# Selective state-space scan followed by a top-2 mixture-of-experts layer

A Trainium2 kernel in raw Bass, and a series of changes to it. Each change is traced through the code, then its result is given.

The kernel runs two phases on five engine programs that are ordered by hand-written semaphores. The first phase walks 52 blocks of 20 time steps as a software pipeline: in trip i, sixteen steps s serve different blocks, such as i + 3, i + 2, i and i - 2, for input normalization, convolution, step size, scan, output and router logits. Block data lives in SBUF tensors, some with two slots chosen by j % 2, and products pass through PSUM regions such as PA, PZ and YB. VV goes to DRAM as X2d and YA, and the router logits go from LGS to LGd. Two experts are chosen per token, for the early tokens at the end of the first phase; the second phase handles the rest, gathers rows by indirect DMA, adds the expert results into YA and normalizes the rows into the output.

## The inputs

The reference program's inputs, by name, type and shape:

~~~text
L0_attn_x: float32 [8, 1024, 256]
L0_attn_norm_w: float32 [256]
L0_attn_W_in: float32 [1024, 256]
L0_attn_conv_w: float32 [512, 1, 4]
L0_attn_conv_b: float32 [512]
L0_attn_W_dt: float32 [512, 512]
L0_attn_b_dt: float32 [512]
L0_attn_W_B: float32 [16, 512]
L0_attn_W_C: float32 [16, 512]
L0_attn_A_log: float32 [512, 16]
L0_attn_D_param: float32 [512]
L0_attn_W_out: float32 [256, 512]
L0_attn_residual_scale: float32 []
L0_ffn_w_router: float32 [256, 8]
L0_ffn_w1: float32 [8, 256, 1024]
L0_ffn_b1: float32 [8, 1024]
L0_ffn_w2: float32 [8, 1024, 256]
L0_ffn_b2: float32 [8, 256]
~~~

## The kernel

This version passes the check below. Parts that the changes do not touch are left out, as marked.

~~~python
import numpy as np
import concourse.bass as bass
from concourse import mybir
from contextlib import ExitStack
F32 = mybir.dt.float32
I32 = mybir.dt.int32
U32 = mybir.dt.uint32
ALU = mybir.AluOpType
ACT = mybir.ActivationFunctionType
AX = mybir.AxisListType
B, L, DM, DI, NS = 8, 1024, 256, 512, 16
E, HF, CAP = 8, 1024, 768
T = 20
NB = 52
LP = NB * T
NC = 2 * NB
NQ = 2 * NC
CH = 704
def ok(j):
    return 0 <= j < NB
class Router:
    def __init__(self, RB, IO):
# ... lines 23 to 31 left out
class Part:
    def __init__(self, rt, lo, hi):
        def tok(t):
            return t[:, 8 * lo:8 * hi]
# ... lines 36 to 42 left out
    def each(self, t):
        return t.unsqueeze(2).to_broadcast(self.shape)
def logits_less_top(eng, t, done, k):
    eng.tensor_reduce(t.top, t.lg, AX.X, ALU.max).then_inc(done, 1)
    eng.wait_ge(done, k + 1)
    eng.tensor_tensor(t.p, t.lg, t.each(t.top), ALU.subtract).then_inc(done, 1)
def probabilities(eng, t, done, k):
    eng.tensor_reduce(t.sum, t.p, AX.X, ALU.add).then_inc(done, 1)
    eng.wait_ge(done, k + 1)
    eng.reciprocal(t.sum, t.sum).then_inc(done, 1)
    eng.wait_ge(done, k + 2)
    eng.tensor_tensor(t.p, t.p, t.each(t.sum), ALU.mult).then_inc(done, 1)
def choice(eng, t, n, done, k):
    eng.wait_ge(done, k)
    eng.tensor_reduce(t.pk[n], t.p, AX.X, ALU.max).then_inc(done, 1)
    eng.wait_ge(done, k + 1)
    eng.tensor_tensor(t.vl[n], t.p, t.each(t.pk[n]), ALU.is_ge).then_inc(done, 1)
    eng.wait_ge(done, k + 2)
    eng.scalar_tensor_tensor(t.vl[n], t.vl[n], -100.0, t.io, ALU.mult, ALU.add).then_inc(done, 1)
    eng.wait_ge(done, k + 3)
    eng.tensor_reduce(t.ek[n], t.vl[n], AX.X, ALU.min).then_inc(done, 1)
    eng.wait_ge(done, k + 4)
    eng.tensor_tensor(t.oh[n], t.vl[n], t.each(t.ek[n]), ALU.is_equal).then_inc(done, 1)
    if n == 0:
        eng.wait_ge(done, k + 5)
        eng.scalar_tensor_tensor(t.p, t.oh[0], -4.0, t.p, ALU.mult, ALU.add).then_inc(done, 1)
def both_choices(eng, t, done, k):
    eng.wait_ge(done, k)
    oh0, oh1 = [t.oh[n].rearrange("p (j b) e -> p j b e", b=8) for n in range(2)]
    eng.tensor_tensor(t.mm, oh0, oh1, ALU.add).then_inc(done, 1)
EARLY = 7
def ssm_phase(nc, d, YA, X2d, LGd, Bd, Cd, RB, IOE):
    ctx = ExitStack()
    with ctx:
        def sb(name, shape, dt=F32):
            return ctx.enter_context(nc.sbuf_tensor(name, shape, dt))
        def sem(name):
            return ctx.enter_context(nc.semaphore(name))
        DA = sb("DA", [128, 4, 8, 4, 16, 11])
        H = sb("H", [128, 3, 4, CH])
        BB = sb("BB", [128, 2, 16, 4, 10])
        CB = sb("CB", [128, 2, 16, 4, 10])
        WIN = RB[:, 0:2048].rearrange("p (k n) -> p k n", k=2)
        WDT = RB[:, 2048:4096].rearrange("p (k n) -> p k n", k=4)
        WBC = sb("WBC", [128, 4, 64])
        WO = sb("WO", [128, 4, 256])
        WR = sb("WR", [128, 2, 8])
        ID = sb("ID", [128, 128])
        MEAN = sb("MEAN", [128, 128])
        CD = sb("CD", [128, 4, 4, 128])
        SM = sb("SM", [128, 96])
        AS = SM[:, 0:64].rearrange("p (a n) -> p a n", a=4)
        CW = SM[:, 64:80].rearrange("p (a k) -> p a k", a=4)
        PV = SM[:, 80:92].rearrange("p (k a) -> p k a", k=3)
        NW = SM[:, 92:94]
        SC = SM[:, 94:96]
        CST = sb("CST", [128, 4])
        XT = sb("XT", [128, 2, 2, 160])
        XN = sb("XN", [128, 2, 2, 160])
        RST = sb("RST", [128, 160])
        XB = sb("XB", [128, 4, 8, 23])
        TA = sb("TA", [128, 4, 8, 20])
        TB = sb("TB", [128, 4, 8, 20])
        XC = sb("XC", [128, 2, 4, 8, 20])
        DX = sb("DX", [128, 2, 4, 8, 21])
        DT = sb("DT", [128, 2, 4, 8, 20])
        SG = sb("SG", [128, 2, 4, 8, 21])
        Z = sb("Z", [128, 4, 8, 20])
        BS = sb("BS", [16, 2, 8, 10])
        CS = sb("CS", [64, 4, 8, 10])
        XR = sb("XR", [80, 2, 256])
        VV = sb("VV", [80, 2, 256])
        BN = sb("BN", [80, 2, 6])
        MVR = sb("MVR", [80, 2, 2])
        NM = sb("NME", [80, 2])
        SD = sb("SD", [80, 2])
        X2T = sb("X2T", [128, 4, 80])
        LGS = sb("LGS", [80, 2, 8])
        SQ = sb("SQ", [128, 4, 64])
        SN = sb("SN", [128, 2, 4])
        HALF = sb("HALF", [128, 4])
        FC = sb("FC", [128, 2, 4])
        CAR = sb("CAR", [128, 4, 64])
        PM = ctx.enter_context(nc.psum_tensor("PM", [128, 2048], F32))
        PAZ = ctx.enter_context(nc.psum_tensor("PAZ", [128, 1024], F32))
        PA, PZ = PAZ[:, 0:512], PAZ[:, 512:1024]
        BOTH = PAZ[:].rearrange("p (m n) -> p m n", m=2)[:, :, 0:320]
        YB = [ctx.enter_context(nc.psum_tensor(f"YB{i}", [128, 512], F32)) for i in range(2)]
        s_small, s_wload, s_pre, s_prea = sem("small"), sem("wload"), sem("pre"), sem("prea")
        s_xt = [sem("xt0"), sem("xt1")]
        s_bd = [sem("bd0"), sem("bd1")]
        s_cd = [sem("cd0"), sem("cd1")]
        s_bb = [sem(f"bb{n}") for n in range(2)]
        s_cb = [sem(f"cb{n}") for n in range(2)]
        s_xr, s_x2d, s_ya, s_lgd = sem("xr"), sem("x2d"), sem("ya"), sem("lgd")
        s_sq, s_ms, s_root, s_rs, s_xb, s_th, s_ex = (
            sem("sq"), sem("ms"), sem("root"), sem("rs"), sem("xb"), sem("th"), sem("ex"))
        s_bcs, s_ln, s_dth, s_tg, s_z64, s_da, s_x2t, s_hsq = (
            sem("bcs"), sem("sp"), sem("dth"), sem("tg"), sem("z64"), sem("da"), sem("x2t"), sem("hsq"))
        s_halo, s_sgh, s_dx, s_dxh, s_hc, s_slot = sem("halo"), sem("sgh"), sem("dx"), sem("dxh"), sem("hc"), sem("slot")
        s_min, s_dt, s_xn, s_pow, s_fac, s_car = (
            sem("min"), sem("dt"), sem("xn"), sem("pow"), sem("fac"), sem("car"))
        s_ve, s_sd, s_x2 = sem("ve"), sem("sd"), sem("x2")
        s_br, s_ssum, s_cv, s_gt, s_dtp = sem("br"), sem("ssum"), sem("cv"), sem("gt"), sem("dtp")
        s_nrm, s_ys, s_op, s_tr, s_lg = sem("nrm"), sem("ys"), sem("op"), sem("tr"), sem("lg")
        s_xc, s_u, s_sg, s_m1, s_ca, s_scan, s_red = (
# ... lines 149 to 152 left out
        KD = 0.5 / (0.0495 + 1e-8)
        PRE_C, PRE_CV, PRE_W, N_PRE = 9, 27, 29, 35
# ... lines 155 to 161 left out
        W_ALL = 16 * len(loads)
        def cols(c):
            return 11 if c < NC - 1 else 1 + (L - 1) % 10
        def rows(c):
            return min(10, cols(c))
        def decays(c, g):
            return DA[:, c % 4, 4 * g:4 * g + 4].rearrange("p b a n t -> p b (a n t)")[:, :, 0:64 * cols(c)]
        def U(c):
            return PM[:, 320 * (c % 2):320 * (c % 2) + 320].rearrange("p (a b t) -> p a b t", a=4, b=8)
        def DBX(u):
            return PM[:, 640 + CH * (u % 2):640 + CH * (u % 2) + CH]
        def YP(q):
            return YB[q % 2][:, 0:160]
        def NP(q):
            return YB[1 - q % 2][:, 256:384]
        def two(j):
            return 32 * (j // 2 + 1)
        def one(j):
            return 16 * (j // 2 + 1)
# ... lines 181 to 198 left out
        def wait_free(eng, users, i, k):
            for n in range(1, 3 * len(users)):
                w, m = i + (k - n) // len(users), (k - n) % len(users)
                ahead, done, value = users[m]
                if ok(w + ahead):
                    eng.wait_ge(done, value(w + ahead))
                    return
        def parts(j):
            lo, hi = max(T * j - 10, 0), min(T * j + 10, L)
            cut = min(hi, (lo // 128 + 1) * 128)
            return [(l, h, l - (T * j - 10)) for l, h in ((lo, cut), (cut, hi)) if h > l]
        def lg_done(j):
            return 16 * 8 * sum(len(parts(k)) for k in range(j))
        def lg_out(eng, j):
            eng.wait_ge(s_lgs, j + 1)
            for g in range(2):
                for b in range(4):
                    for l, h, r in parts(j):
                        eng.dma_start(LGd[l % 128:l % 128 + h - l, 8 * (l // 128) + 4 * g + b, :],
                                      LGS[20 * b + r:20 * b + r + h - l, g, :]).then_inc(s_lgd, 16)
        def sync_program(eng):
            eng.dma_start(SM[:], d["small"]).then_inc(s_small, 16)
            eng.dma_start(XT[:, 0], d["xT"][0]).then_inc(s_xt[0], 16)
            eng.dma_start(ID[:], d["ident"]).then_inc(s_small, 16)
            eng.dma_start(IOE, d["consts"][:, 448:456]).then_inc(s_el, 16)
            for i in range(-4, NB + 3):
                for s in range(16):
                    r, u = s // 4, s % 4
                    q = 4 * i + r
                    if s == 0 and ok(i + 4) and i + 4 > 0:
                        j = i + 4
                        if j >= 2:
                            eng.wait_ge(s_xn, j - 1)
                        eng.dma_start(XT[:, j % 2], d["xT"][j]).then_inc(s_xt[j % 2], 16)
                    if u == 0 and 0 <= q + 1 < NQ:
                        p = q + 1
# ... lines 235 to 241 left out
                    if u == 1 and 0 <= q + 1 < NQ:
# ... lines 243 to 245 left out
                        if p >= 2:
                            eng.wait_ge(s_hc, 4 * (p - 2) + 4)
                        eng.dma_start(CB[:, p % 2].rearrange("p n b t -> p (n b t)"),
                                      Cd[c, g].rearrange("n e -> (n e)").partition_broadcast(128)
                                      ).then_inc(s_cb[p % 2], 16)
                    if s == 1 and ok(i - 3) and i - 3 < NB - 1:
                        lg_out(eng, i - 3)
                    if s == 1 and i == NB - 1:
                        j = (128 * EARLY - 1 + 10) // T
                        eng.wait_ge(s_lgd, lg_done(j + 1))
                        eng.wait_ge(s_gt, 2 * NB)
                        eng.dma_start(early.lg, LGd[:, 0:8 * EARLY]).then_inc(s_el, 16)
                    if s == 2 and ok(i - 2):
                        j = i - 2
                        eng.wait_ge(s_x2, 2 * (j + 1))
                        for to, done in ((X2d, s_x2d), (YA, s_ya)):
                            for g in range(2):
                                for b in range(4):
                                    r0 = LP * (4 * g + b) + T * j
                                    eng.dma_start(to[r0:r0 + T, :], VV[20 * b:20 * b + 20, g, :]).then_inc(done, 16)
                    if s == 11 and ok(i + 2):
                        j = i + 2
                        q0 = (2 * j) % 4
                        for gg in range(2):
                            eng.wait_ge(s_bcs, 4 * j + 1)
                            eng.dma_start(
                                Bd[2 * j:2 * j + 2, gg].rearrange("c n e -> n c e"),
                                BS[:, :, 4 * gg:4 * gg + 4, :].rearrange("n c b t -> n c (b t)")
                            ).then_inc(s_bd[j % 2], 16)
                            eng.wait_ge(s_bcs, 4 * j + 4)
                            eng.dma_start(
                                Cd[2 * j:2 * j + 2, gg].rearrange("c n e -> n c e"),
                                CS[32:48, q0:q0 + 2, 4 * gg:4 * gg + 4, :].rearrange("n c b t -> n c (b t)")
                            ).then_inc(s_cd[j % 2], 16)
                    if s == 14 and ok(i):
                        if i > 0:
                            eng.wait_ge(s_v, i)
                        for g in range(2):
                            for b in range(4):
                                eng.dma_start(XR[20 * b:20 * b + 20, g, :],
                                              d["xp"][4 * g + b, T * i:T * i + T, :]).then_inc(s_xr, 16)
            eng.wait_ge(s_x2d, 128 * NB)
            eng.wait_ge(s_ya, 128 * NB)
            for n in range(2):
                eng.wait_ge(s_bd[n], two(NB - 2 + n))
                eng.wait_ge(s_cd[n], two(NB - 2 + n))
        def scalar_program(eng):
            for dst, src in loads:
                eng.dma_start(dst, src).then_inc(s_wload, 16)
# ... lines 295 to 300 left out
            DUE = [0, 3, 3, 10, 12, 18, 19, 27, 35, 41, 43, 50, 56, 56, 58, 64, 64]
            def exp_a(j, n):
                c = 2 * j + n // 2
                v = decays(c, n % 2).rearrange("p b (a t) -> p b a t", t=cols(c))[:, :, :, 1:cols(c)]
                eng.activation(v, v, ACT.Exp, scale=16.0).then_inc(s_da, 1)
            def last_tanh(n0, n1):
                j, c = NB - 1, NC - 1
                k = cols(c)
                for n in range(n0, n1):
                    a, m = n // 16, n % 16
                    eng.activation(
                        DA[:, c % 4].rearrange("p b a n t -> p b (a n t)")[:, :, 0:64 * k].rearrange(
                            "p b (a n t) -> p b a n t", a=4, n=16)[:, :, a, m, 1:k],
                        DT[:, j % 2, a, :, 10:9 + k], ACT.Tanh, scale=AS[:, a, m:m + 1]).then_inc(s_z64, 1)
            for i in range(-4, NB + 3):
                for s in range(16):
                    q = 4 * i + s // 4
                    if s % 4 == 0 and 1 <= q <= NQ - 2:
                        eng.wait_ge(s_scan, 4 * q)
                        if q >= 2:
                            eng.wait_ge(s_nrm, q - 1)
                        eng.activation(SQ[:], H[:, (q - 1) % 3].rearrange(
                            "p u (a t) -> p u a t", t=11)[:, :, :, 10], ACT.Square).then_inc(s_hsq, 1)
                    if s == 0 and ok(i + 3):
                        j = i + 3
                        eng.wait_ge(s_xt[j % 2], one(j))
                        if ok(i):
                            eng.wait_ge(s_sg, i + 1)
                        elif ok(i + 1):
                            eng.wait_ge(s_xc, i + 2)
                        eng.activation(TB[:, 0:2].rearrange("p a b t -> p a (b t)"), XT[:, j % 2],
                                       ACT.Square).then_inc(s_sq, 1)
                    if s == 1 and ok(i + 3):
                        j = i + 3
                        eng.wait_ge(s_ssum, j + 1)
                        if ok(i + 2):
                            eng.wait_ge(s_br, 2 * j - 1)
                        if j > 0:
                            eng.wait_ge(s_xn, j)
                        eng.activation(RST[:], PA[:, 320:480], ACT.Copy).then_inc(s_ms, 1)
                    if s == 1 and ok(i + 2):
                        j = i + 2
                        eng.wait_ge(s_br, 2 * j + 2)
                        if j > 0:
                            eng.wait_ge(s_halo, j)
                        eng.activation(XB[:, :, :, 3:23].rearrange("p (m a) b t -> p m (a b) t", m=2),
                                       BOTH.rearrange("p m (n t) -> p m n t", t=20), ACT.Copy).then_inc(s_xb, 1)
                    if s == 5 and ok(i + 2):
                        j = i + 2
                        eng.wait_ge(s_cv, 2 * (j + 1))
                        if ok(i + 3):
                            eng.wait_ge(s_ssum, j + 2)
                        eng.activation(TB[:].rearrange("p (m a) b t -> p m (a b t)", m=2), BOTH, ACT.Tanh).then_inc(s_th, 1)
                    if s in (1, 3, 5) and 0 < i < NB - 1:
                        exp_a(i, (s + 1) // 2)
                    if i == 0 and s == 1:
                        exp_a(0, 3)
                    if i == NB - 1 and s < 8:
# ... lines 359 to 361 left out
                        if s == 7:
                            eng.wait_ge(s_z64, 64 * (NB + 1))
                            exp_a(i, 2)
                            exp_a(i, 3)
                    if s == 9 and ok(i + 2):
                        j = i + 2
                        if j > 0:
                            eng.wait_ge(s_dt, j)
                        for n, (p, m) in enumerate(((PA, 1), (PZ, 0))):
                            eng.wait_ge(s_dtp, 2 * j + n + 1)
# ... lines 372 to 377 left out
                        if j >= 1:
                            eng.wait_ge(s_bd[(j - 1) % 2], two(j - 1))
                        eng.activation(BS[:], pv[0:16], ACT.Copy).then_inc(s_bcs, 1)
                        if j >= 2:
                            eng.wait_ge(s_cd[j % 2], two(j - 2))
                        eng.activation(CS[32:48, q0:q0 + 2, :, 1:10], pv[32:48, :, :, 0:9],
                                       ACT.Copy).then_inc(s_bcs, 1)
                        eng.activation(CS[32:48, q0 + 1, :, 0:1], pv[32:48, 0, :, 9:10],
                                       ACT.Copy).then_inc(s_bcs, 1)
                        if j >= 1:
                            eng.wait_ge(s_cd[(j - 1) % 2], two(j - 1))
                        eng.activation(CS[32:48, (q0 + 2) % 4, :, 0:1], pv[32:48, 1, :, 9:10],
                                       ACT.Copy).then_inc(s_bcs, 1)
                    if s == 11 and ok(i - 2):
                        j = i - 2
# ... lines 393 to 395 left out
                        eng.activation(X2T[:].rearrange("p a b -> p (a b)"), PA[:, 0:320],
                                       ACT.Copy).then_inc(s_x2t, 1)
                    if s == 12:
                        if ok(i + 2):
                            j = i + 2
                            eng.wait_ge(s_min, j + 1)
                            eng.activation(TA[:], TA[:], ACT.Ln, bias=CST[:, 3:4]).then_inc(s_ln, 1)
                        if ok(i + 3):
                            j = i + 3
                            eng.wait_ge(s_ms, j + 1)
                            eng.activation(RST[:], RST[:], ACT.Ln, bias=CST[:, 0:1]).then_inc(s_root, 1)
                        if ok(i + 2):
                            j = i + 2
                            eng.wait_ge(s_ln, j + 1)
                            eng.activation(TA[:], TA[:], ACT.Tanh, bias=CST[:, 2:3], scale=KD).then_inc(s_dth, 1)
                        if ok(i + 3):
                            j = i + 3
                            eng.wait_ge(s_root, j + 1)
                            eng.activation(RST[:], RST[:], ACT.Exp, scale=-0.5).then_inc(s_rs, 1)
                    if s == 14 and ok(i + 1):
                        j = i + 1
                        eng.wait_ge(s_gt, 2 * (j + 1))
                        if ok(i + 2):
                            eng.wait_ge(s_xc, j + 2)
                        eng.activation(TB[:].rearrange("p (m a) b t -> p m (a b t)", m=2), BOTH, ACT.Tanh,
                                       scale=0.5).then_inc(s_tg, 1)
                    if ok(i + 1):
                        j = i + 1
                        c0 = (2 * j) % 4
                        for n in range(DUE[s], DUE[s + 1]):
                            a, m = n // 16, n % 16
                            if n == 0:
                                eng.wait_ge(s_dt, j + 1)
                                if j == 0:
                                    eng.wait_ge(s_pre, N_PRE)
# ... lines 431 to 433 left out
                            eng.activation(
                                DA[:, c0 + k0:c0 + k1, :, a, m, 1:11].rearrange("p c b t -> p b c t"),
                                DT[:, j % 2, a].rearrange("p b (c t) -> p b c t", c=2)[:, :, k0:k1], ACT.Tanh,
                                scale=AS[:, a, m:m + 1]).then_inc(s_z64, 1)
                    if s == 15 and ok(i + 1):
                        eng.wait_ge(s_z64, 64 * (i + 2))
                        exp_a(i + 1, 0 if i >= 0 else 2)
                    if s == 6 and i == NB:
                        eng.wait_ge(s_er, 2)
                        eng.activation(early.p, early.p, ACT.Exp).then_inc(s_ee, 1)
            lg_out(eng, NB - 1)
            eng.wait_ge(s_lgd, lg_done(NB))
        def vector_program(eng):
            eng.memset(MEAN[:], 1.0 / 256).then_inc(s_pre, 1)
            eng.memset(HALF[:], -0.5).then_inc(s_pre, 1)
            for col, val in enumerate((1e-6, 1e-5, -0.0505 * KD, 1.0)):
                eng.memset(CST[:, col:col + 1], val).then_inc(s_pre, 1)
            eng.memset(CS[:], 0.0).then_inc(s_pre, 1)
            eng.memset(XB[:, :, :, 0:3], 0.0).then_inc(s_pre, 1)
            eng.memset(SG[:, 0, :, :, 0:1], 0.0).then_inc(s_pre, 1)
# ... lines 454 to 472 left out
            def vw(t):
                return t.rearrange("p a b t -> p b a t")
            def dt_x(c):
                j, t = c // 2, slice(10 * (c % 2), 10 * (c % 2) + 10)
                eng.wait_ge(s_dt, j + 1)
                eng.wait_ge(s_xc, j + 1)
                if c >= 2:
                    eng.wait_ge(s_m1, 8 * (c - 1))
# ... lines 481 to 508 left out
            def scan(q, u):
# ... lines 510 to 512 left out
                if u == 0:
                    if q >= 2:
                        eng.wait_ge(s_da, q - 1)
                    if c == NC - 1:
                        eng.wait_ge(s_slot, 1)
                    if q >= 3:
                        eng.wait_ge(s_ys, 3 * (q - 2))
# ... lines 520 to 522 left out
            def norm_sum(q):
                eng.wait_ge(s_nrm, q + 1)
                if q >= 2:
                    eng.wait_ge(s_pow, q - 1)
                eng.tensor_reduce(SN[:, q % 2], NP(q).rearrange("p (u a) -> p u a", u=4), AX.X,
                                  ALU.add).then_inc(s_red, 1)
            def z_out(q):
# ... lines 530 to 535 left out
                if q % 4 == 0 and j > 0:
                    eng.wait_ge(s_op, j)
                    eng.wait_ge(s_sgh, j)
                eng.wait_ge(s_sg, j + 1)
                eng.tensor_tensor(o, yv, vw(SG[:, j % 2, :, 4 * g:4 * g + 4, 10 * cc:10 * cc + k]),
                                  ALU.mult).then_inc(s_z, 1)
            for i in range(-4, NB + 3):
                live = ok(i)
                for s in range(16):
                    r, u = s // 4, s % 4
                    q = 4 * i + r
                    if s == 6 and ok(i + 2):
                        j = i + 2
                        eng.wait_ge(s_th, j + 1)
                        if j >= 2:
                            eng.wait_ge(s_dtp, 2 * (j - 1))
                            eng.wait_ge(s_dx, j - 1)
                        eng.scalar_tensor_tensor(
                            XC[:, j % 2].rearrange("p (m a) b t -> p m (a b t)", m=2),
                            TB[:].rearrange("p (m a) b t -> p m (a b t)", m=2), 1.0, BOTH,
                            ALU.add, ALU.mult).then_inc(s_xc, 1)
                    if live and u % 2 == 0:
                        mult(q, u)
# ... lines 559 to 570 left out
                    if s == 6 and i == NB:
                        eng.wait_ge(s_el, 32)
                        eng.wait_ge(s_dtp, 2 * NB)
                        logits_less_top(eng, early, s_er, 0)
                        eng.wait_ge(s_ee, 1)
# ... lines 576 to 578 left out
                    if s == 14 and i == NB:
                        choice(eng, early, 1, s_er, 11)
                        both_choices(eng, early, s_er, 16)
                    if s == 13 and ok(i - 1):
                        j = i - 1
                        eng.wait_ge(s_op, j + 1)
                        eng.wait_ge(s_xr, 128 * (j + 1))
                        if j > 0:
                            eng.wait_ge(s_x2d, 128 * j)
                            eng.wait_ge(s_ya, 128 * j)
                            eng.wait_ge(s_tr, j)
                        eng.scalar_tensor_tensor(
                            VV[:].rearrange("p a b -> p (a b)"), XR[:].rearrange("p a b -> p (a b)"), 2.0,
                            PZ[0:80, :], ALU.mult, ALU.add).then_inc(s_v, 1)
                        eng.wait_ge(s_v, j + 1)
                        for g in range(2):
                            eng.bn_stats(BN[:, g], VV[:, g]).then_inc(s_bn, 1)
                        eng.wait_ge(s_bn, 2 * (j + 1))
                        if j > 0:
# ... lines 598 to 600 left out
                    if s == 15 and ok(i + 1):
                        j = i + 1
                        eng.wait_ge(s_tg, j + 1)
                        if j >= 2:
                            eng.wait_ge(s_z, 4 * (j - 1))
                        eng.scalar_tensor_tensor(
                            SG[:, j % 2, :, :, 1:21].rearrange("p (m a) b t -> p m (a b) t", m=2),
                            TB[:].rearrange("p (m a) b t -> p m (a b) t", m=2), 1.0,
                            BOTH.rearrange("p m (n t) -> p m n t", t=20), ALU.add, ALU.mult).then_inc(s_sg, 1)
                    if s == 15 and ok(i - 2):
                        j = i - 2
                        eng.wait_ge(s_lg, j + 1)
                        if j > 0:
                            eng.wait_ge(s_lgd, lg_done(j))
                        eng.tensor_copy(LGS[:].rearrange("p a b -> p (a b)"), PA[0:80, 320:336]).then_inc(s_lgs, 1)
        def gpsimd_program(eng):
            eng.wait_ge(s_pre, PRE_CV)
            for i in range(-4, NB + 3):
                live = ok(i)
                for s in range(16):
                    r, u = s // 4, s % 4
                    q = 4 * i + r
                    if s == 5 and ok(i + 1):
                        j = i + 1
                        if j >= 2:
                            eng.wait_ge(s_ys, 12 * (j - 2) + 10)
                        eng.wait_ge(s_xc, j + 1)
                        eng.tensor_tensor(DX[:, j % 2, :, :, 1:21], XC[:, j % 2],
                                          PV[:, 2, :].unsqueeze(2).unsqueeze(3).to_broadcast([128, 4, 8, 20]),
                                          ALU.mult).then_inc(s_dx, 1)
                        if j > 0:
                            eng.tensor_copy(DX[:, j % 2, :, :, 0:1], DX[:, 1 - j % 2, :, :, 20:21]).then_inc(s_dxh, 1)
                    if s == 8 and ok(i + 2) and ok(i + 3):
                        j = i + 2
                        eng.wait_ge(s_cv, 2 * (j + 1))
                        eng.tensor_copy(XB[:, :, :, 0:3], XB[:, :, :, 20:23]).then_inc(s_halo, 1)
                    if s == 14 and ok(i - 1):
                        j = i - 1
                        eng.wait_ge(s_mv, 2 * (j + 1))
                        eng.tensor_scalar(NM[:], MVR[:, :, 0], -1.0, 0.0, ALU.mult, ALU.add).then_inc(s_ve, 1)
                        eng.tensor_scalar(SD[:], MVR[:, :, 1], 1.0, 1e-5, ALU.mult, ALU.add).then_inc(s_ve, 1)
                        eng.wait_ge(s_ve, 2 * (j + 1))
# ... lines 643 to 647 left out
                    if s == 10 and ok(i + 2):
                        j = i + 2
                        eng.wait_ge(s_ex, 4 * (j + 1))
                        eng.tensor_scalar(TA[:], TA[:], 1e13, 0.0, ALU.min, ALU.max).then_inc(s_min, 1)
                    if s == 14 and ok(i + 2):
                        j = i + 2
                        eng.wait_ge(s_dth, j + 1)
                        if j >= 2:
                            eng.wait_ge(s_z64, 64 * (j - 1))
                            eng.wait_ge(s_u, 2 * j - 1)
                        eng.tensor_scalar(DT[:, j % 2], TA[:], 0.0495 / 0.5, 0.0505, ALU.mult, ALU.add).then_inc(s_dt, 1)
                    if s == 1 and ok(i) and i > 0:
                        j = i
                        eng.wait_ge(s_sg, j)
                        if j >= 2:
                            eng.wait_ge(s_z, 4 * (j - 1))
                        eng.tensor_copy(SG[:, j % 2, :, :, 0:1], SG[:, 1 - j % 2, :, :, 20:21]).then_inc(s_sgh, 1)
                    if u == 2 and 1 <= q <= NQ - 2:
                        p = q - 1
# ... lines 667 to 682 left out
                    if i == NB - 2 and s == 0:
                        k = cols(NC - 1)
                        eng.memset(DA[:, (NC - 1) % 4].rearrange("p b a n t -> p b (a n t)")[:, :, 0:64 * k].rearrange(
                            "p b (a t) -> p b a t", t=k)[:, :, :, 0], 0.0).then_inc(s_slot, 1)
                    if live:
                        k, n = cols(q // 2), rows(q // 2)
# ... lines 689 to 692 left out
                        eng.wait_ge(s_scan, 4 * q + u + 1)
                        eng.tensor_tensor(h, h, cb, ALU.mult).then_inc(s_hc, 1)
        def tensor_program(eng):
            def y_sum(q, n0, n1):
# ... lines 697 to 701 left out
                if n0 == 0:
                    c, g = q // 2, q % 2
                    j, cc = c // 2, c % 2
                    eng.wait_ge(s_dx, j + 1)
                    if j > 0:
                        eng.wait_ge(s_dxh, j)
# ... lines 708 to 717 left out
            def project(j, c0, p):
                for a in range(2):
                    for k in range(2):
                        mm = eng.matmul(p[:, 160 * a:160 * a + 160], WIN[:, k, c0 + 128 * a:c0 + 128 * a + 128],
                                        XN[:, j % 2, k], start=k == 0, stop=k == 1)
                return mm
            def conv(j, m, p):
                eng.matmul(p[:, 0:320].rearrange("p (a n) -> p a n", a=2), ID[:],
                           PV[:, 0, 2 * m:2 * m + 2].unsqueeze(2).to_broadcast([128, 2, 160]), start=True, stop=False)
                for a in range(2):
                    for k in range(4):
                        mm = eng.matmul(p[:, 160 * a:160 * a + 160].rearrange("p (b t) -> p b t", b=8),
                                        CD[:, k, 2 * m + a], XB[:, 2 * m + a, :, k:k + 20],
                                        start=False, stop=a == 1 and k == 3)
                return mm
            def dt_proj(j, m, p):
                for a in range(2):
                    c = 256 * m + 128 * a
                    for k in range(4):
                        mm = eng.matmul(p[:, 160 * a:160 * a + 160], WDT[:, k, c:c + 128],
                                        XC[:, j % 2, k].rearrange("p b t -> p (b t)"), start=k == 0, stop=k == 3)
                return mm
# ... lines 740 to 834 left out
            def _(eng):
                sync_program(eng)
            @block.scalar
            def _(eng):
                scalar_program(eng)
            @block.vector
            def _(eng):
                vector_program(eng)
            @block.gpsimd
            def _(eng):
                gpsimd_program(eng)
            @block.tensor
            def _(eng):
                tensor_program(eng)
def moe_phase(nc, d, YA, X2d, LGd, out, RB):
    ctx = ExitStack()
    with ctx:
        def sb(name, shape, dt=F32):
            return ctx.enter_context(nc.sbuf_tensor(name, shape, dt))
        def sem(name):
            return ctx.enter_context(nc.semaphore("m_" + name))
# ... lines 856 to 859 left out
        XR = sb("XRE", [128, 2, 6, 256])
        XT = sb("XTE", [128, 2, 2, 768])
        HT = sb("HT", [128, 8, 768])
        YS = sb("YS", [128, 3, 2, 256])
        LO = sb("LO", [128, 2, 2, 8, 128])
        HI = sb("HI", [128, 2, 64, 96])
        GT = sb("GT", [128, 2, 48])
        MC = sb("MC", [128, 456])
        ID, TRI, IOL, TK, IO = MC[:, 0:128], MC[:, 128:256], MC[:, 256:384], MC[:, 384:448], MC[:, 448:456]
        ONE = sb("ONE2", [128, 128])
        MK = sb("MK", [128, 8, 64])
        CI = sb("CI", [128, 8, 64])
        POS = sb("POS", [128, 64, 8])
        rt = Router(RB, IO)
        VL, OH, MM, R, PK, EK = rt.vl, rt.oh, rt.mm, rt.r, rt.pk, rt.ek
        late = Part(rt, EARLY, 8)
        BK, DR, SL, LW, GA = [sb(n, [128, 2, 64]) for n in ("BK", "DR", "SL", "LW", "GA")]
        IX = sb("IX", [128, 3, 2, 64], I32)
        IG = sb("IG", [128, 2, 48], I32)
        BN = sb("BN2", [128, 4, 8, 6])
        MV = sb("MV2", [128, 4, 8, 2])
        SD = sb("SD2", [128, 8, 8])
        NM = sb("NM", [128, 8, 8])
        HALF = sb("HALF2", [128, 8])
        PB = [ctx.enter_context(nc.psum_tensor(f"PE{i}", [128, 512], F32)) for i in range(8)]
# ... lines 885 to 896 left out
        RT_P, RT_MM, RT_G, RT_IX = 6, 21, 37, 42
        XRW = X2d
        XF = HI[:].rearrange("p a b c -> p (a b c)").rearrange("p (k j n) -> p k j n", k=6, j=8)
        YF = HT[:].rearrange("p a b -> p (a b)").rearrange("p (k j n) -> p k j n", k=3, j=8)
        YB = YA.rearrange("(b r) n -> b r n", b=B)
        GP = PB[1][:, 0:96]
        IOP = PB[7][:, 0:128]
        def rows(b):
            return XF[:, b] if b < 6 else YF[:, b - 6]
        def bank(n):
            return PB[(2 + n) % 8]
        def evacuated(n):
            if n < 3:
                return s_xtc, n + 1
            e, k = (n - 3) // 22, (n - 3) % 22
            if k < 16:
                return (s_hr, s_hv)[k % 2], 8 * e + k // 2 + 1
            if k < 19:
                return s_xtc, 3 * (e + 1) + k - 15
            return s_ys, 3 * e + k - 18
        def hidden(e, m, h):
            return 3 + 22 * e + 2 * m + h
        def turned(e, c):
            return c if e == 0 else 22 * e - 3 + c
        def result(e, c):
            return 22 * (e + 1) + c
        def shares(b):
            return (6, 7) if b < B - 1 else (4, 6)
        def sync_program(eng):
            eng.dma_start(late.lg, LGd[:, 8 * EARLY:64]).then_inc(s_lg, 16)
            for n in range(3):
                eng.wait_ge(s_yo[n], 32 * E)
            eng.wait_ge(s_y, 3 * E)
            for b in range(B):
                eng.dma_start(rows(b), YB[b, 10:10 + L, :].rearrange("(p j) n -> p j n", p=128)).then_inc(s_xf[b], 16)
            for b in range(B):
                o = out[L * b:L * b + L, :].rearrange("(p j) n -> p j n", p=128)
                ja, jp = shares(b)
                eng.wait_ge(s_x3a, 6 * b + ja)
                eng.dma_start(o[:, 0:ja], rows(b)[:, 0:ja]).then_inc(s_out, 16)
                eng.wait_ge(s_x3p, b + jp - ja)
                eng.wait_ge(s_x3v, b + 8 - jp)
                eng.dma_start(o[:, ja:8], rows(b)[:, ja:8]).then_inc(s_out, 16)
            eng.wait_ge(s_out, 32 * B)
# ... lines 941 to 947 left out
            def load_w(e):
                if e >= E:
                    return
                if e >= 2:
                    eng.wait_ge(s_h, 16 * (e - 1))
                eng.dma_start(W1[:, e % 2], d["w1"][e].rearrange("(a p) n -> p a n", p=128)).then_inc(s_wl[e % 2], 16)
                if e >= 2:
                    eng.wait_ge(s_y, 3 * (e - 1))
                eng.dma_start(W2[:, e % 2], d["w2"][e].rearrange("(a p) n -> p a n", p=128)).then_inc(s_wl[e % 2], 16)
# ... lines 957 to 1081 left out
            def normed(b):
                eng.wait_ge(s_nm, b + 1)
                for j in range(shares(b)[1], 8):
                    eng.tensor_scalar(rows(b)[:, j], rows(b)[:, j], SD[:, b, j:j + 1], NM[:, b, j:j + 1],
                                      ALU.mult, ALU.add).then_inc(s_x3v, 1)
# ... lines 1087 to 1099 left out
        def gpsimd_program(eng):
            eng.wait_ge(s_rt, RT_G)
            eng.wait_ge(s_ld, 16)
            for c in range(8):
                j = slice(8 * c, 8 * c + 8)
                eng.wait_ge(s_eq[1], c + 1)
                eng.tensor_tensor(HI[:, 1, j, 0:48], HI[:, 1, j, 48:96], TK[:, j].unsqueeze(2).to_broadcast([128, 8, 48]),
                                  ALU.mult).then_inc(s_row[1], 1)
                for n in (1, 0):
                    eng.wait_ge(s_row[n], c + 1 if n else 8 * (c + 1))
                    eng.tensor_tensor(HI[:, n, j, 48:96], HI[:, n, j, 48:96],
                                      GA[:, n, j].unsqueeze(2).to_broadcast([128, 8, 48]), ALU.mult).then_inc(s_gate[n], 1)
            def load_e(e):
                if e >= E:
                    return
                if e >= 2:
                    eng.wait_ge(s_xt, 3 * (e - 1))
                for c in range(6):
                    eng.indirect_dma_start(
                        out=XR[:, e % 2, c], out_offset=None, in_=XRW,
                        in_offset=bass.IndirectOffsetOnAxis(ap=IG[:, 0, 6 * e + c:6 * e + c + 1].bitcast(U32), axis=0),
                        bounds_check=B * LP - 1, oob_is_err=False).then_inc(s_xe[e % 2][c // 2], 16)
            eng.wait_ge(s_rt, RT_IX)
            load_e(0)
            load_e(1)
            for e in range(E):
                load_e(e + 2)
                for c in range(3):
                    i = 3 * e + c
                    for h in range(2):
                        eng.wait_ge(s_yg, 2 * i + h + 1)
                        if c == 0 and h == 0 and e > 0:
                            for n in range(3):
                                eng.wait_ge(s_yo[n], 32 * e)
                        eng.indirect_dma_start(
                            out=YA, out_offset=bass.IndirectOffsetOnAxis(
                                ap=IG[:, 1, 2 * i + h:2 * i + h + 1].bitcast(U32), axis=0),
                            in_=YS[:, i % 3, h], in_offset=None, bounds_check=B * LP - 1, oob_is_err=False,
                            compute_op=ALU.add).then_inc(s_yo[i % 3], 16)
            for b in range(B):
                x = rows(b)
                eng.wait_ge(s_mv, 8 * (b + 1))
                eng.tensor_scalar(SD[:, b], MV[:, b % 4, :, 1], 1.0, 1e-5, ALU.mult, ALU.add).then_inc(s_va, 1)
                eng.tensor_scalar(NM[:, b], MV[:, b % 4, :, 0], -1.0, 0.0, ALU.mult, ALU.add).then_inc(s_va, 1)
                eng.wait_ge(s_va, 3 * b + 2)
                eng.tensor_tensor(SD[:, b], SD[:, b], HALF[:], ALU.pow).then_inc(s_va, 1)
                eng.wait_ge(s_va, 3 * b + 3)
                eng.tensor_tensor(NM[:, b], NM[:, b], SD[:, b], ALU.mult).then_inc(s_nm, 1)
                eng.wait_ge(s_nm, b + 1)
                for j in range(*shares(b)):
                    eng.tensor_scalar(x[:, j], x[:, j], SD[:, b, j:j + 1], NM[:, b, j:j + 1],
                                      ALU.mult, ALU.add).then_inc(s_x3p, 1)
# ... lines 1152 to 1209 left out
            def _(eng):
                sync_program(eng)
            @block.scalar
            def _(eng):
                scalar_program(eng)
            @block.vector
            def _(eng):
                vector_program(eng)
            @block.gpsimd
            def _(eng):
                gpsimd_program(eng)
            @block.tensor
            def _(eng):
                tensor_program(eng)
def build(nc, d, out):
    YA = nc.dram_tensor("YA", [B * LP, DM], F32, kind="Internal").ap()
    X2d = nc.dram_tensor("X2d", [B * LP, DM], F32, kind="Internal").ap()
    LGd = nc.dram_tensor("LGd", [128, 8 * B, E], F32, kind="Internal").ap()
    Bd = nc.dram_tensor("Bd", [NC, 2, NS, 40], F32, kind="Internal").ap()
    Cd = nc.dram_tensor("Cd", [NC, 2, NS, 40], F32, kind="Internal").ap()
    with ExitStack() as ctx:
        RB = ctx.enter_context(nc.sbuf_tensor("RB", [128, 4096], F32))
        IOE = ctx.enter_context(nc.sbuf_tensor("IOE", [128, 8], F32))
        ssm_phase(nc, d, YA, X2d, LGd, Bd, Cd, RB[:], IOE[:])
        moe_phase(nc, d, YA, X2d, LGd, out, RB[:])
def kernel(**inputs):
# ... lines 1236 to 1266 left out
    for n, v in arrays.items():
        v = np.ascontiguousarray(v)
        feed[f"in_{n}"] = v
        d[n] = nc.dram_tensor(f"in_{n}", v.shape, mybir.dt.from_np(v.dtype), kind="ExternalInput").ap()
    out = nc.dram_tensor("out_y", [B * L, DM], F32, kind="ExternalOutput").ap()
# ... lines 1272 to 1275 left out
~~~

## The check

Each version is built for the chip and then run in the instruction-level simulator with its race detector on. The run must end, and the outputs must be finite and agree with the reference within bounds. A version can fail by a data race (a PSUM bank conflict among them), a semaphore race, a deadlock, NaN or inf, wrong values, a read of memory that it has not written, or a refusal by the build. The simulator fills memory that was never written with NaN and refuses most reads of bytes that still belong to an earlier tile.

## Change 1, to the kernel above

~~~diff
--- before.py
+++ after.py
@@ -582,10 +582,10 @@
                     if s == 13 and ok(i - 1):
                         j = i - 1
                         eng.wait_ge(s_op, j + 1)
-                        eng.wait_ge(s_xr, 128 * (j + 1))
+                        eng.wait_ge(s_xr, 64 * (j + 1))
                         if j > 0:
-                            eng.wait_ge(s_x2d, 128 * j)
-                            eng.wait_ge(s_ya, 128 * j)
+                            eng.wait_ge(s_x2d, 64 * j)
+                            eng.wait_ge(s_ya, 64 * j)
                             eng.wait_ge(s_tr, j)
                         eng.scalar_tensor_tensor(
                             VV[:].rearrange("p a b -> p (a b)"), XR[:].rearrange("p a b -> p (a b)"), 2.0,
~~~

The vector program's waits on s_xr, s_x2d and s_ya before the write of VV use multiples of 64 in place of 128. Two things are to be checked: whether s_xr at 64 * (j + 1) means that all of XR for block j has landed, and whether s_x2d and s_ya at 64 * j mean that every store out of VV for earlier blocks has finished.

At s == 14 sync loads XR with eight transfers, `for g in range(2)` by `for b in range(4)`, each ending in `.then_inc(s_xr, 16)`. One block therefore adds 128. For block 0 vector now waits for s_xr to reach 64 and then reads the whole of XR in the `scalar_tensor_tensor` into VV. The eight transfers are in flight together. The Trainium skill, page "DMA: Bandwidth & Descriptors", states that a transfer runs on several engines which finish independently, and that an intermediate count does not say which bytes have landed. Four of the eight transfers, or parts of all of them, can make up 64, so the wait does not show that all rows of `XR[20 * b:20 * b + 20, g, :]` have landed.

The stores have the same shape: per block eight go to X2d and eight to YA, adding 128 to each of s_x2d and s_ya. At j = 1 the value 64 is half of block 0's stores, so it does not mean that every store out of VV has finished. That second fault stands below `if j > 0:`, so block 0's wait on s_xr is met first.

Verdict: it fails with a semaphore race.

Result: the version failed with a semaphore race.

~~~text
SemaphoreRace: DVE (I-10531) waits for semaphore $114 xr >= 64, which can be met by SP (I-113) (incremented it to 16), SP (I-114) (incremented it to 32), SP (I-115) (incremented it to 48), SP (I-116) (incremented it to 64) and also by SP (I-117) (incremented it to 80), SP (I-118) (incremented it to 96), SP (I-119) (incremented it to 112), SP (I-120) (incremented it to 128): on hardware the wait may pass after either.
~~~

## Change 2, to the kernel above

~~~diff
--- before.py
+++ after.py
@@ -117,7 +117,7 @@
         NM = sb("NME", [80, 2])
         SD = sb("SD", [80, 2])
         X2T = sb("X2T", [128, 4, 80])
-        LGS = sb("LGS", [80, 2, 8])
+        LGS = sb("LGS", [80, 2, 2, 8])
         SQ = sb("SQ", [128, 4, 64])
         SN = sb("SN", [128, 2, 4])
         HALF = sb("HALF", [128, 4])
@@ -208,14 +208,13 @@
             cut = min(hi, (lo // 128 + 1) * 128)
             return [(l, h, l - (T * j - 10)) for l, h in ((lo, cut), (cut, hi)) if h > l]
         def lg_done(j):
-            return 16 * 8 * sum(len(parts(k)) for k in range(j))
+            return 16 * 4 * sum(len(parts(k)) for k in range(j))
         def lg_out(eng, j):
             eng.wait_ge(s_lgs, j + 1)
-            for g in range(2):
-                for b in range(4):
-                    for l, h, r in parts(j):
-                        eng.dma_start(LGd[l % 128:l % 128 + h - l, 8 * (l // 128) + 4 * g + b, :],
-                                      LGS[20 * b + r:20 * b + r + h - l, g, :]).then_inc(s_lgd, 16)
+            for b in range(4):
+                for l, h, r in parts(j):
+                    eng.dma_start(LGd[l % 128:l % 128 + h - l, 8 * (l // 128) + b:8 * (l // 128) + b + 5:4, :],
+                                  LGS[20 * b + r:20 * b + r + h - l, j % 2]).then_inc(s_lgd, 16)
         def sync_program(eng):
             eng.dma_start(SM[:], d["small"]).then_inc(s_small, 16)
             eng.dma_start(XT[:, 0], d["xT"][0]).then_inc(s_xt[0], 16)
@@ -259,10 +258,9 @@
                         j = i - 2
                         eng.wait_ge(s_x2, 2 * (j + 1))
                         for to, done in ((X2d, s_x2d), (YA, s_ya)):
-                            for g in range(2):
-                                for b in range(4):
-                                    r0 = LP * (4 * g + b) + T * j
-                                    eng.dma_start(to[r0:r0 + T, :], VV[20 * b:20 * b + 20, g, :]).then_inc(done, 16)
+                            for b in range(4):
+                                eng.dma_start(to.rearrange("(g b r) n -> b r g n", g=2, b=4)[b, T * j:T * j + T],
+                                              VV[20 * b:20 * b + 20]).then_inc(done, 16)
                     if s == 11 and ok(i + 2):
                         j = i + 2
                         q0 = (2 * j) % 4
@@ -280,12 +278,12 @@
                     if s == 14 and ok(i):
                         if i > 0:
                             eng.wait_ge(s_v, i)
-                        for g in range(2):
-                            for b in range(4):
-                                eng.dma_start(XR[20 * b:20 * b + 20, g, :],
-                                              d["xp"][4 * g + b, T * i:T * i + T, :]).then_inc(s_xr, 16)
-            eng.wait_ge(s_x2d, 128 * NB)
-            eng.wait_ge(s_ya, 128 * NB)
+                        for b in range(4):
+                            eng.dma_start(XR[20 * b:20 * b + 20],
+                                          d["xp"].rearrange("(g b) r n -> b r g n", g=2)[b, T * i:T * i + T]
+                                          ).then_inc(s_xr, 16)
+            eng.wait_ge(s_x2d, 64 * NB)
+            eng.wait_ge(s_ya, 64 * NB)
             for n in range(2):
                 eng.wait_ge(s_bd[n], two(NB - 2 + n))
                 eng.wait_ge(s_cd[n], two(NB - 2 + n))
@@ -582,10 +580,10 @@
                     if s == 13 and ok(i - 1):
                         j = i - 1
                         eng.wait_ge(s_op, j + 1)
-                        eng.wait_ge(s_xr, 128 * (j + 1))
+                        eng.wait_ge(s_xr, 64 * (j + 1))
                         if j > 0:
-                            eng.wait_ge(s_x2d, 128 * j)
-                            eng.wait_ge(s_ya, 128 * j)
+                            eng.wait_ge(s_x2d, 64 * j)
+                            eng.wait_ge(s_ya, 64 * j)
                             eng.wait_ge(s_tr, j)
                         eng.scalar_tensor_tensor(
                             VV[:].rearrange("p a b -> p (a b)"), XR[:].rearrange("p a b -> p (a b)"), 2.0,
@@ -610,9 +608,9 @@
                     if s == 15 and ok(i - 2):
                         j = i - 2
                         eng.wait_ge(s_lg, j + 1)
-                        if j > 0:
-                            eng.wait_ge(s_lgd, lg_done(j))
-                        eng.tensor_copy(LGS[:].rearrange("p a b -> p (a b)"), PA[0:80, 320:336]).then_inc(s_lgs, 1)
+                        if j > 1:
+                            eng.wait_ge(s_lgd, lg_done(j - 1))
+                        eng.tensor_copy(LGS[:, j % 2].rearrange("p a b -> p (a b)"), PA[0:80, 320:336]).then_inc(s_lgs, 1)
         def gpsimd_program(eng):
             eng.wait_ge(s_pre, PRE_CV)
             for i in range(-4, NB + 3):
~~~

Transfers for both values of g are merged into one DMA, the counts on s_xr, s_x2d, s_ya and s_lgd are halved, and LGS gets two slots. Two things are to be checked: whether s_lgd reaching lg_done(j - 1) proves block j - 2 has left its LGS slot while another block's stores may be in flight, and whether each merged DMA pairs the same elements on both sides.

`parts(0)` is one piece, rows 0 to 10, and `parts(1)` is one piece, rows 10 to 30, so each block issues four stores and adds 64 to the single s_lgd. Vector skips the wait for j = 0 and j = 1, fills both slots and raises s_lgs to 2. Sync's `lg_out` waits only for s_lgs, so the stores of block 1 do not wait for block 0's count on s_lgd. At j = 2 vector waits for lg_done(1) = 64. The Trainium skill, page "DMA: Bandwidth & Descriptors", states that completion is not first-in first-out per issuing engine. Two stores of block 0 and two of block 1 also make 64, so the wait does not prove that block 0 has left `LGS[:, 0]`, which the copy then overwrites.

The pairing itself is right. The slice `8 * (l // 128) + b:8 * (l // 128) + b + 5:4` picks columns b and b + 4, as `4 * g + b` did. The rearranged xp, X2d and YA run row, g, n against `XR[20 * b:20 * b + 20]` and `VV[20 * b:20 * b + 20]`, and four transfers give the 64 awaited. The fault is the shared count on s_lgd.

Verdict: it fails with a semaphore race.

Result: the version failed with a semaphore race.

~~~text
SemaphoreRace: DVE (I-10212) waits for semaphore $117 lgd >= 64, which can be met by SP (I-213) (incremented it to 16), SP (I-214) (incremented it to 32), SP (I-215) (incremented it to 48), SP (I-216) (incremented it to 64) and also by SP (I-266) (incremented it to 80), SP (I-267) (incremented it to 96), SP (I-268) (incremented it to 112), SP (I-269) (incremented it to 128): on hardware the wait may pass after either.
~~~

## Change 3, to the kernel above

~~~diff
--- before.py
+++ after.py
@@ -117,7 +117,7 @@
         NM = sb("NME", [80, 2])
         SD = sb("SD", [80, 2])
         X2T = sb("X2T", [128, 4, 80])
-        LGS = sb("LGS", [80, 2, 8])
+        LGS = sb("LGS", [80, 2, 2, 8])
         SQ = sb("SQ", [128, 4, 64])
         SN = sb("SN", [128, 2, 4])
         HALF = sb("HALF", [128, 4])
@@ -134,7 +134,8 @@
         s_cd = [sem("cd0"), sem("cd1")]
         s_bb = [sem(f"bb{n}") for n in range(2)]
         s_cb = [sem(f"cb{n}") for n in range(2)]
-        s_xr, s_x2d, s_ya, s_lgd = sem("xr"), sem("x2d"), sem("ya"), sem("lgd")
+        s_xr, s_x2d, s_ya = sem("xr"), sem("x2d"), sem("ya")
+        s_lgd = [sem("lgd0"), sem("lgd1")]
         s_sq, s_ms, s_root, s_rs, s_xb, s_th, s_ex = (
             sem("sq"), sem("ms"), sem("root"), sem("rs"), sem("xb"), sem("th"), sem("ex"))
         s_bcs, s_ln, s_dth, s_tg, s_z64, s_da, s_x2t, s_hsq = (
@@ -207,15 +208,16 @@
             lo, hi = max(T * j - 10, 0), min(T * j + 10, L)
             cut = min(hi, (lo // 128 + 1) * 128)
             return [(l, h, l - (T * j - 10)) for l, h in ((lo, cut), (cut, hi)) if h > l]
-        def lg_done(j):
-            return 16 * 8 * sum(len(parts(k)) for k in range(j))
+        def lg_written(eng, j):
+            for k in (j - 1, j):
+                if ok(k):
+                    eng.wait_ge(s_lgd[k % 2], 16 * 4 * sum(len(parts(m)) for m in range(k % 2, k + 1, 2)))
         def lg_out(eng, j):
             eng.wait_ge(s_lgs, j + 1)
-            for g in range(2):
-                for b in range(4):
-                    for l, h, r in parts(j):
-                        eng.dma_start(LGd[l % 128:l % 128 + h - l, 8 * (l // 128) + 4 * g + b, :],
-                                      LGS[20 * b + r:20 * b + r + h - l, g, :]).then_inc(s_lgd, 16)
+            for b in range(4):
+                for l, h, r in parts(j):
+                    eng.dma_start(LGd[l % 128:l % 128 + h - l, 8 * (l // 128) + b:8 * (l // 128) + b + 5:4, :],
+                                  LGS[20 * b + r:20 * b + r + h - l, j % 2]).then_inc(s_lgd[j % 2], 16)
         def sync_program(eng):
             eng.dma_start(SM[:], d["small"]).then_inc(s_small, 16)
             eng.dma_start(XT[:, 0], d["xT"][0]).then_inc(s_xt[0], 16)
@@ -252,17 +254,16 @@
                         lg_out(eng, i - 3)
                     if s == 1 and i == NB - 1:
                         j = (128 * EARLY - 1 + 10) // T
-                        eng.wait_ge(s_lgd, lg_done(j + 1))
+                        lg_written(eng, j)
                         eng.wait_ge(s_gt, 2 * NB)
                         eng.dma_start(early.lg, LGd[:, 0:8 * EARLY]).then_inc(s_el, 16)
                     if s == 2 and ok(i - 2):
                         j = i - 2
                         eng.wait_ge(s_x2, 2 * (j + 1))
                         for to, done in ((X2d, s_x2d), (YA, s_ya)):
-                            for g in range(2):
-                                for b in range(4):
-                                    r0 = LP * (4 * g + b) + T * j
-                                    eng.dma_start(to[r0:r0 + T, :], VV[20 * b:20 * b + 20, g, :]).then_inc(done, 16)
+                            for b in range(4):
+                                eng.dma_start(to.rearrange("(g b r) n -> b r g n", g=2, b=4)[b, T * j:T * j + T],
+                                              VV[20 * b:20 * b + 20]).then_inc(done, 16)
                     if s == 11 and ok(i + 2):
                         j = i + 2
                         q0 = (2 * j) % 4
@@ -280,12 +281,12 @@
                     if s == 14 and ok(i):
                         if i > 0:
                             eng.wait_ge(s_v, i)
-                        for g in range(2):
-                            for b in range(4):
-                                eng.dma_start(XR[20 * b:20 * b + 20, g, :],
-                                              d["xp"][4 * g + b, T * i:T * i + T, :]).then_inc(s_xr, 16)
-            eng.wait_ge(s_x2d, 128 * NB)
-            eng.wait_ge(s_ya, 128 * NB)
+                        for b in range(4):
+                            eng.dma_start(XR[20 * b:20 * b + 20],
+                                          d["xp"].rearrange("(g b) r n -> b r g n", g=2)[b, T * i:T * i + T]
+                                          ).then_inc(s_xr, 16)
+            eng.wait_ge(s_x2d, 64 * NB)
+            eng.wait_ge(s_ya, 64 * NB)
             for n in range(2):
                 eng.wait_ge(s_bd[n], two(NB - 2 + n))
                 eng.wait_ge(s_cd[n], two(NB - 2 + n))
@@ -442,7 +443,7 @@
                         eng.wait_ge(s_er, 2)
                         eng.activation(early.p, early.p, ACT.Exp).then_inc(s_ee, 1)
             lg_out(eng, NB - 1)
-            eng.wait_ge(s_lgd, lg_done(NB))
+            lg_written(eng, NB - 1)
         def vector_program(eng):
             eng.memset(MEAN[:], 1.0 / 256).then_inc(s_pre, 1)
             eng.memset(HALF[:], -0.5).then_inc(s_pre, 1)
@@ -582,10 +583,10 @@
                     if s == 13 and ok(i - 1):
                         j = i - 1
                         eng.wait_ge(s_op, j + 1)
-                        eng.wait_ge(s_xr, 128 * (j + 1))
+                        eng.wait_ge(s_xr, 64 * (j + 1))
                         if j > 0:
-                            eng.wait_ge(s_x2d, 128 * j)
-                            eng.wait_ge(s_ya, 128 * j)
+                            eng.wait_ge(s_x2d, 64 * j)
+                            eng.wait_ge(s_ya, 64 * j)
                             eng.wait_ge(s_tr, j)
                         eng.scalar_tensor_tensor(
                             VV[:].rearrange("p a b -> p (a b)"), XR[:].rearrange("p a b -> p (a b)"), 2.0,
@@ -610,9 +611,9 @@
                     if s == 15 and ok(i - 2):
                         j = i - 2
                         eng.wait_ge(s_lg, j + 1)
-                        if j > 0:
-                            eng.wait_ge(s_lgd, lg_done(j))
-                        eng.tensor_copy(LGS[:].rearrange("p a b -> p (a b)"), PA[0:80, 320:336]).then_inc(s_lgs, 1)
+                        if j > 1:
+                            lg_written(eng, j - 2)
+                        eng.tensor_copy(LGS[:, j % 2].rearrange("p a b -> p (a b)"), PA[0:80, 320:336]).then_inc(s_lgs, 1)
         def gpsimd_program(eng):
             eng.wait_ge(s_pre, PRE_CV)
             for i in range(-4, NB + 3):
~~~

Transfers for both values of g are merged into one DMA with halved counts, LGS gets two slots, and s_lgd splits into two semaphores by block parity, awaited through lg_written. Two things are to be checked: whether each wait in lg_written can be met only by the blocks it counts, early.lg load included, and whether each merged DMA pairs the same elements on both sides.

Before filling `LGS[:, j % 2]` for j > 1, vector calls `lg_written(eng, j - 2)`, which awaits blocks j - 3 (if there is one) and j - 2 on their own parities. On block j - 2's semaphore the next adder is block j, whose `lg_out` needs s_lgs at j + 1, raised only by the copy behind this wait. On the other parity block j - 1 may be in flight, but vector awaited the count through j - 3 before the copy that released block j - 1. At j = 3, for example, s_lgd[0] >= 64 was already awaited at j = 2, before block 2 could start.

For the early load j = 905 // 20 = 45, and block 45 covers rows 890 to 910, past row 895, the last one loaded. Sync has issued blocks up to 48, yet copies 46 and 47 followed full counts through 44 and 45. The final call awaits both totals.

In the merged stores the step of 4 picks columns b and b + 4, opposite g = 0 and 1 of LGS. The rearranged xp, X2d and YA run row, g, n with batch 4g + b, as XR and VV do. Four transfers of 16 make the 64 per block awaited on s_xr, s_x2d and s_ya.

Verdict: it passes the check.

Result: the version passed the check.
